# A change to a kernel

A Trainium2 kernel in raw Bass for eight cores. Each change is traced through the code before it is run; then its result is given, and at the end why.

## The inputs

From the reference program:

~~~python
kernel_name = 'mk_prb_d1_jaxref_1024_f42a8c'
def setup_inputs(seed: int = 0):
    np.random.seed(seed)
    _w = jnp.asarray
    def _L0_attn_setup():
        import jax, jax.numpy as jnp
        import numpy as np
        B, T = (4, 2048)
        D_MODEL = 1024
        N_HEADS = 8
        HEAD_DIM = 256
        KV_LRANK = 64
        def _orthogonalize_per_head(w):
            chunks = w.reshape(N_HEADS, HEAD_DIM, D_MODEL)
            def ns(m):
                A = m @ m.T
                Bm = 1.5 * jnp.eye(HEAD_DIM, dtype=m.dtype) - 0.5 * A
                return Bm @ m
            return jax.vmap(ns)(chunks).reshape(w.shape)
        key = jax.random.key(seed)
        ks = jax.random.split(key, 6)
        def lin(k, out_dim, in_dim):
            bound = 1.0 / np.sqrt(in_dim)
            return jax.random.uniform(k, (out_dim, in_dim), jnp.float32, -bound, bound)
        Wq = _orthogonalize_per_head(lin(ks[0], N_HEADS * HEAD_DIM, D_MODEL))
        return {'x': jax.random.normal(ks[1], (B, T, D_MODEL), jnp.float32), 'Wq': Wq, 'Wkv_down': lin(ks[2], KV_LRANK, D_MODEL), 'Wk_up': lin(ks[3], N_HEADS * HEAD_DIM, KV_LRANK), 'Wv_up': lin(ks[4], N_HEADS * HEAD_DIM, KV_LRANK), 'Wo': lin(ks[5], D_MODEL, N_HEADS * HEAD_DIM)}
    _L0_attn_in = _L0_attn_setup()
    def _L0_ffn_setup():
        import jax, jax.numpy as jnp
        import numpy as np
        HIDDEN = 1024
        INNER = 4096
        def _weight_quant(w):
            scale = 1.0 / jnp.clip(jnp.mean(jnp.abs(w)), 1e-05)
            wq = jnp.clip(jnp.round(w * scale), -1.0, 1.0) / scale
            return w + jax.lax.stop_gradient(wq - w)
        def _act_quant(x):
            scale = 127.0 / jnp.clip(jnp.max(jnp.abs(x), axis=-1, keepdims=True), 1e-05)
            xq = jnp.clip(jnp.round(x * scale), -128.0, 127.0) / scale
            return x + jax.lax.stop_gradient(xq - x)
        def _bitlinear(x, w):
            return jnp.einsum('bsi,oi->bso', _act_quant(x), _weight_quant(w))
        key = jax.random.key(seed)
        k0, k1, k2, k3 = jax.random.split(key, 4)
        x = jax.random.normal(k0, (4, 2048, HIDDEN), dtype=jnp.float32)
        w_gate = jax.random.normal(k1, (INNER, HIDDEN), dtype=jnp.float32) / np.sqrt(HIDDEN)
        w_up = jax.random.normal(k2, (INNER, HIDDEN), dtype=jnp.float32) / np.sqrt(HIDDEN)
        w_down = jax.random.normal(k3, (HIDDEN, INNER), dtype=jnp.float32) / np.sqrt(INNER)
        return {'x': x, 'w_gate': w_gate, 'w_up': w_up, 'w_down': w_down}
    _L0_ffn_in = _L0_ffn_setup()
    _d = {
        "L0_attn_x": _L0_attn_in["x"],
        "L0_attn_Wq": _L0_attn_in["Wq"],
        "L0_attn_Wkv_down": _L0_attn_in["Wkv_down"],
        "L0_attn_Wk_up": _L0_attn_in["Wk_up"],
        "L0_attn_Wv_up": _L0_attn_in["Wv_up"],
        "L0_attn_Wo": _L0_attn_in["Wo"],
        "L0_ffn_w_gate": _L0_ffn_in["w_gate"],
        "L0_ffn_w_up": _L0_ffn_in["w_up"],
        "L0_ffn_w_down": _L0_ffn_in["w_down"],
    }
    _x0 = _d["L0_attn_x"]
    _d["L0_attn_x"] = jax.random.normal(jax.random.fold_in(jax.random.key(seed), 1), (8, 4096, 1024), dtype=_x0.dtype)
    del _x0
    return _d
~~~

## The kernel

This version passes the check below. Parts that the changes do not touch are left out, as marked.

~~~python
import numpy as np
import ml_dtypes
import contextlib
import concourse.bass as bass
import concourse.mybir as mybir
from concourse.bass_utils import run_bass_kernel_spmd
F32 = mybir.dt.float32
BF16 = mybir.dt.bfloat16
AF = mybir.ActivationFunctionType
ALU = mybir.AluOpType
AX = mybir.AxisListType
T = 4096
D = 1024
# ... lines 14 to 17 left out
NTC = T // 128
NDC = D // 128
NW = 96
CM = 12582912.0
ISCL = 0.0625
class Tally:
# ... lines 24 to 28 left out
    def up(self, name, by=1):
        self.n += by
        self.seen[name] = self.n
# ... lines 32 to 43 stand in the diff
    plan += [(14 + 2 * r + g, 5, ("wo", r, g)) for r in range(8) for g in range(2)]
    plan += [(17 + 2 * r, 6, ("m", r)) for r in range(8)]
    by_iter = [[e for ti, _, e in sorted(plan) if ti == it] for it in range(PRO)]
    return by_iter
P2_LAG = 64 + 12
POS = 64 * 32 + P2_LAG + 40
def w_at(j):
    return 64 * (j // 3) + (10, 34, 50)[j % 3]
W_AT = {w_at(j): j for j in range(NW)}
def mean_at(s):
    return (666, 1359)[s - 1]
def abs_at(j):
# ... lines 56 to 61 stand in the diff
    for hu in (g // 32 - 1, g // 32):
        if 0 <= hu < 64:
            found += [(hu, kt) for kt in range(32) if 32 * hu + 5 + (kt * 29) // 32 == g]
    return found
def build(known):
# ... lines 67 to 69 left out
    x_d = dram_in("x", [T, D])
# ... lines 71 to 74 left out
    wo_d = dram_in("Wo", [D, DO])
    wg_d = dram_in("Wg", [NI, D])
    wu_d = dram_in("Wu", [NI, D])
    wd_d = dram_in("Wd", [D, NI])
    id_d = dram_in("ident", [128, 128], BF16)
# ... lines 80 to 86 stand in the diff
    wgT_d = dram("wgT_d", [D, NI])
    wuT_d = dram("wuT_d", [D, NI])
    wdT_d = dram("wdT_d", [NI, D])
    tallies = {}
    with contextlib.ExitStack() as ctx:
        def sbuf(n, s, dt):
            return ctx.enter_context(nc.sbuf_tensor(n, s, dt))
        def sig(name):
            t = Tally(ctx.enter_context(nc.semaphore("s_" + name)),
                      None if known is None else known[name])
            tallies[name] = t
            return t
        def sigs(name, n):
            return [sig(f"{name}{i}") for i in range(n)]
        arA = sbuf("arA", [128, 32768], BF16)
        arB = sbuf("arB", [128, 38912], BF16)
        arC = sbuf("arC", [128, 10240], F32)
# ... lines 104 to 110 stand in the diff
        psF = ctx.enter_context(nc.psum_tensor("psF", [128, 4096], F32))
        def bank(i, n=1):
            return psF[:, i * 512:(i + n) * 512]
        def tbank(i):
            return bank(i).bitcast(BF16)
        rsx = smf[:, 0:32]
        rsh = smf[:, 32:64]
        sgall = smf[:, 64:96]
        suall = smf[:, 96:128]
        sdall = smf[:, 128:160]
        abs_acc = smf[:, 160:256]
        bvec = smf[:, 256:260]
        scw = smf[:, 260:263]
        epsv = smf[:, 264:265]
        mu11 = smf[:, 265:266]
        wsum = smf[:, 266:267]
        sdw = smf[:, 270:271]
# ... lines 128 to 137 stand in the diff
        hqt = [arA[:, b * 4096:(b + 1) * 4096] for b in (0, 1)]
        uto = [arA[:, 8192 + b * 512: 8192 + (b + 1) * 512] for b in (0, 1)]
        def qe(qb, p, half):
# ... lines 141 to 146 left out
        pT = [arB[:, 28672 + b * 512: 29184 + b * 512] for b in range(8)]
        wqs = [arB[:, 28672 + b * 2048: 30720 + b * 2048] for b in (0, 1)]
        wot = [arB[:, 32768 + b * 2048: 34816 + b * 2048] for b in (0, 1)]
# ... lines 150 to 165 stand in the diff
        wvu = sw[:, 1024:2048]
        wkv2T = sw[:, 2048:3072]
        wkvn = sw[0:LR, 3072:4096]
# ... lines 169 to 184 stand in the diff
        p_gate, p_up, p_down, p_wo = sig("p_gate"), sig("p_up"), sig("p_down"), sig("p_wo")
# ... lines 186 to 192 stand in the diff
        by_iter = pro_plan()
        uses = [(v_tr, ("wkv",))]
        for it in range(PRO):
# ... lines 196 to 202 stand in the diff
            return 4 + use_of[e] % 4
        pass_w = []
        for slot, (src, cols, dst) in enumerate(((wg_d, D, wgT_d), (wu_d, D, wuT_d), (wd_d, NI, wdT_d))):
            for i in range(32):
                r, cb = divmod(i, cols // 1024)
                pass_w.append((src[r * 128:(r + 1) * 128, cb * 1024:(cb + 1) * 1024],
# ... lines 209 to 219 left out
        misc = [e for g in sorted(misc_at) for e in misc_at[g]]
        misc_before = {e: misc[i - 1] if i else None for i, e in enumerate(misc)}
        def misc_free(e):
# ... lines 223 to 262 stand in the diff
                sp.dma_start(out=rsm[hu % 4], in_=us[hu % 4][d:d + 1, :].rearrange("o (p c) -> o p c", c=4)).then_inc(
                    *d_r1.up(hu, 16))
                sp.wait_ge(*v_rec.at(hu))
                sp.dma_start(out=rec_d[hu, :].rearrange("(p c) -> p c", c=4), in_=rsr[hu % 4]).then_inc(*d_r2.up(hu, 16))
                sp.wait_ge(*d_r2.at(hu))
                if hu >= 4:
                    sp.wait_ge(*g_u.at(hu - 4))
                elif hu == 0:
                    sp.wait_ge(*a_abs.at(31))
                sp.dma_start(out=rbc[hu % 4][u:u + LR, :], in_=rec_d[hu:hu + 1, :].broadcast_to([LR, 512])).then_inc(
# ... lines 273 to 278 stand in the diff
            for i in range(0, 8, 2):
                sp.dma_start(out=arB[:, 0:32768].rearrange("pp (c i) -> pp c i", i=NI)[:, :, i * 512:(i + 1) * 512],
# ... lines 281 to 289 stand in the diff
                if tc >= 2:
                    sp.wait_ge(*p_down.at(tc - 2))
                sp.dma_start(out=hqt[tc % 2].rearrange("pp (c t) -> pp c t", t=128),
                             in_=hqT_d.rearrange("(c pp) t -> pp c t", pp=128)[:, :, tc * 128:(tc + 1) * 128]).then_inc(
                    *d_hqt[tc % 2].up(tc, 16))
            sp.wait_ge(*p_up.at((NTC - 1, 7)))
            sp.wait_ge(*d_hs.at(NTC - 2))
# ... lines 297 to 305 left out
            sp.wait_ge(*d_hs.at(NTC - 1))
            for tc in range(2, NTC):
                hqt_load(tc)
            sp.wait_ge(*d_y[0].at(NTC - 2))
            sp.wait_ge(*d_y[1].at(NTC - 1))
        def tensor_program(pe):
# ... lines 312 to 318 left out
            for dc in range(NDC):
                t = pe.transpose(tbank(4)[:, dc * LR:(dc + 1) * LR], wkvn[:, dc * 128:(dc + 1) * 128], ident[0:LR, 0:LR])
            t.then_inc(*p_tr.up(("wkv",)))
            def turned(e):
                bank_wait(e)
# ... lines 324 to 332 stand in the diff
                else:
                    pe.wait_ge(*a_lat.at(e[1]))
                    for i in range(4):
                        t = pe.transpose(tbank(tb_of(e))[:, i * LR:(i + 1) * LR],
                                         latE[0][0:LR, e[1] * 512 + i * 128: e[1] * 512 + (i + 1) * 128],
                                         ident[0:LR, 0:LR])
                    t.then_inc(*p_tr.up(e))
# ... lines 340 to 342 left out
                t.then_inc(*p_tr.up(e))
# ... lines 344 to 355 left out
            def latents(ts):
                pe.wait_ge(*v_tr.at(("xn", 4 * ts + 3)))
# ... lines 358 to 369 left out
            def outs(r):
                pe.wait_ge(*a_tr.at(("wo", r, 1)))
# ... lines 372 to 382 left out
                m.then_inc(*p_m.up(r))
# ... lines 384 to 393 left out
            pe.wait_ge(*v_tr.at(("xn", 3)))
# ... lines 395 to 398 left out
            pe.wait_ge(*v_own.at(("wsum", 0)))
            pe.matmul(bank(1)[:, 0:1], ones_t[:, :], wsum, start=True, stop=True).then_inc(*p_mean.up(0))
            def shared(e):
# ... lines 402 to 415 left out
                elif e[0] == "mean":
                    pe.wait_ge(*v_own.at(("wsum", e[1])))
                    pe.matmul(bank(7)[:, 0:1], ones_t[:, :], wsum, start=True, stop=True).then_inc(*p_mean.up(e[1]))
                    return
                else:
                    j = e[1]
                    pe.wait_ge(*g_tern.at(j))
# ... lines 423 to 428 stand in the diff
            pe.wait_ge(*v_own.at(("bvec", 0)))
            pe.wait_ge(*a_q.at(1))
            pe.wait_ge(*g_own.at("zero"))
            for g in range(POS):
                g2 = g - P2_LAG
                if 0 <= g2 < 2048:
# ... lines 435 to 439 left out
                    if kt == 0 and half == 0:
                        pe.wait_ge(*a_misc.at(("bias", n)))
# ... lines 442 to 444 left out
                if g % 2 == 0 and g < 2048:
# ... lines 446 to 452 left out
                    if i == 0 and n >= 2:
                        pe.wait_ge(*a_misc.at(("q", n)))
                    for half in range(2):
                        r = half * LR
                        m = pe.matmul(bank(b + half), qe(qb, p, half)[r:r + LR, j * 128:(j + 1) * 128],
                                      latE[half][r:r + LR, c * 512:(c + 1) * 512], start=True, stop=True)
# ... lines 459 to 464 stand in the diff
                        pe.wait_ge(*a_u.at(hu - 1))
# ... lines 466 to 475 stand in the diff
                for i in range(8):
                    t = pe.transpose(tbank(6 + g % 2)[:, i * 128:(i + 1) * 128],
# ... lines 478 to 484 stand in the diff
                    if tc == 0:
                        pe.wait_ge(*d_wg[isl].at(0))
# ... lines 487 to 489 left out
                    if u >= 3:
                        pe.wait_ge(*a_sil.at(u - 3))
# ... lines 492 to 496 left out
                    if tc == 0:
                        pe.wait_ge(*d_wu[isl].at(0))
                    if u >= 3:
                        pe.wait_ge(*v_mul.at(u - 3))
                    for dc in range(NDC):
                        m = pe.matmul(bank(gu), xqt[tc % 2][:, dc * 128:(dc + 1) * 128],
# ... lines 503 to 508 stand in the diff
                inner_turned(NTC - 1, g)
            for tc in range(NTC):
                b = tc % 2
                pe.wait_ge(*d_ut[b].at(tc))
                if tc == 0:
                    pe.wait_ge(*a_sil.at(8 * NTC - 1))
                    pe.wait_ge(*v_mul.at(8 * NTC - 1))
                elif tc == 1:
                    pe.wait_ge(*a_ht.at((NTC - 1, 3)))
                else:
                    pe.wait_ge(*v_y.at(("wo", tc - 2)))
# ... lines 520 to 524 left out
                pe.wait_ge(*d_hqt[b].at(tc))
                if tc >= 2:
                    pe.wait_ge(*v_y.at(("y", tc - 2)))
                for n in range(2):
                    for ic in range(32):
                        if tc == 0 and ic % 8 == 0:
                            pe.wait_ge(*d_wd[n * 4 + ic // 8].at(0))
                        m = pe.matmul(bank(4 * b + n), hqt[b][:, ic * 128:(ic + 1) * 128],
                                      arB[:, ic * D + n * 512: ic * D + (n + 1) * 512], start=(ic == 0), stop=(ic == 31))
                m.then_inc(*p_down.up(tc))
        def vector_program(ve):
            ve.memset(epsv, 1e-5).then_inc(*v_own.up("eps"))
# ... lines 537 to 574 stand in the diff
                                   tbank(4)[:, 0:512].rearrange("pp (c r) -> pp c r", r=LR))
            i.then_inc(*v_tr.up(("wkv",)))
            for it in range(PRO + 1):
                if it < NTC:
# ... lines 579 to 586 stand in the diff
                        ve.wait_ge(*p_tr.at(e))
                        ve.tensor_copy(arA.rearrange("pp (c t) -> pp c t", t=T)[:, :, tc * 128:(tc + 1) * 128],
                                       tbank(tb_of(e)).rearrange("pp (c t) -> pp c t", t=128)).then_inc(*v_tr.up(e))
                    elif e[0] == "ln":
                        ts = e[1]
                        ve.wait_ge(*p_tr.at(e))
# ... lines 593 to 598 left out
                    elif e[0] == "m":
                        r = e[1]
                        ve.wait_ge(*p_m.at(r))
                        ve.tensor_copy(mcat.rearrange("pp (j n) -> pp j n", n=D)[:, :, r * 128:(r + 1) * 128],
                                       bank(0).rearrange("pp (j n) -> pp j n", n=128)).then_inc(*v_m.up(r))
            def mean(s, b):
                ve.wait_ge(*p_mean.at(s))
                ve.tensor_scalar(bvec[:, s:s + 1], bank(b)[:, 0:1], 1.0 / (NI * D), 1e-5, op0=ALU.mult, op1=ALU.max).then_inc(
# ... lines 607 to 616 stand in the diff
            ve.reduce_sum(wsum, abs_acc[:, 0:32], axis=AX.X).then_inc(*v_own.up(("wsum", 0)))
            mean(0, 1)
            def sums_inverse(hu):
# ... lines 620 to 622 left out
                ve.reciprocal(rsr[hu % 4], rsm[hu % 4]).then_inc(*v_rec.up(hu))
            for g in range(POS):
                for s in (1, 2):
                    if g == mean_at(s) - 20:
                        ve.wait_ge(*a_abs.at(32 * s + 31))
                        ve.reduce_sum(wsum, abs_acc[:, 32 * s: 32 * s + 32], axis=AX.X).then_inc(*v_own.up(("wsum", s)))
# ... lines 629 to 633 left out
                if g % 2 == 0 and g < 2048:
# ... lines 635 to 638 left out
                    ve.tensor_reduce(mx[n % 2].rearrange("pp (x c) -> pp c x", c=8)[:, c, j * 2: j * 2 + 2],
                                     bank((k1 % 2) * 2, 2).rearrange("pp (h k) -> pp h k", h=2), axis=AX.X,
                                     op=ALU.max).then_inc(*v_max.up(k1))
                    if i == 31:
                        ve.wait_ge(*v_max.at(k1))
                        if n >= 2:
# ... lines 645 to 650 stand in the diff
                ve.wait_ge(*v_own.at(("hmax", tc, 3)))
                ve.tensor_reduce(s[0], hacc[b], axis=AX.X, op=ALU.max).then_inc(*v_own.up(("hm", tc)))
                ve.wait_ge(*v_own.at(("hm", tc)))
                ve.tensor_scalar(s[1], s[0], suall[:, tc:tc + 1], 1e-5, op0=ALU.mult, op1=ALU.max).then_inc(
                    *v_own.up(("hclip", tc)))
                ve.wait_ge(*v_own.at(("hclip", tc)))
                ve.tensor_scalar(rsh[:, tc:tc + 1], s[1], 1.0 / 127.0, None, op0=ALU.mult)
                ve.reciprocal(s[2], s[1]).then_inc(*v_own.up(("hr", tc)))
                ve.wait_ge(*v_own.at(("hr", tc)))
                if tc >= 2:
                    ve.wait_ge(*a_th.at((tc - 2, 3)))
                ve.tensor_scalar(sxv[b], s[2], 127.0, suall[:, tc:tc + 1], op0=ALU.mult, op1=ALU.mult).then_inc(
                    *v_hs.up(tc))
            def inner_out(tc, k):
                ve.wait_ge(*a_th.at((tc, k)))
                if tc >= 1:
                    ve.wait_ge(*p_tr.at(("hq", tc - 1, k)))
                ve.tensor_scalar(hq[:, k * 1024:(k + 1) * 1024], h32[tc % 2][:, k * 1024:(k + 1) * 1024], -CM, None,
                                 op0=ALU.add).then_inc(*v_hq.up((tc, k)))
            for tc in range(NTC):
                b = tc % 2
                for isl in range(8):
# ... lines 673 to 685 stand in the diff
                if tc == 0:
                    sums_inverse(63)
# ... lines 688 to 690 left out
            ve.tensor_scalar(sdall, rsh, sdw, None, op0=ALU.mult).then_inc(*v_own.up("sd"))
            ve.wait_ge(*v_own.at("sd"))
            for tc in range(NTC):
# ... lines 694 to 698 left out
                ve.tensor_tensor(out32[b], bank(4 * b + 2, 2), x4[b], op=ALU.add).then_inc(*v_y.up(("wo", tc)))
                ve.wait_ge(*v_y.at(("wo", tc)))
                ve.wait_ge(*p_down.at(tc))
                ve.scalar_tensor_tensor(out32[b], bank(4 * b, 2), sdall[:, tc:tc + 1], out32[b],
                                        op0=ALU.mult, op1=ALU.add).then_inc(*v_y.up(("y", tc)))
        def scalar_program(ac):
            def queries_out(n, b):
                qb, p = divmod(n, 4)
                ac.activation(qe(qb, p, 0)[0:LR, :], bank(b)[0:LR, :], AF.Copy)
# ... lines 708 to 718 stand in the diff
                        ac.wait_ge(*v_own.at(("rstd", it - 2)))
                    ac.activation(st[it % 2][0], mv[it % 3][:, 1:2], AF.Sqrt, bias=epsv, scale=1.0).then_inc(
                        *a_sd.up(it))
                if 1 <= it <= NTC:
                    tc = it - 1
                    b = tc % 2
# ... lines 725 to 731 stand in the diff
                        h = e[1]
                        o = (h % 4) * 128 + (h // 4) * LR
                        ac.wait_ge(*p_w.at(h))
                        ac.activation(wpT.rearrange("pp (c r) -> pp c r", r=512)[:, :, o:o + LR],
                                      bank(0).rearrange("pp (c r) -> pp c r", r=LR), AF.Copy, scale=ISCL).then_inc(
                            *a_w.up(h))
                    elif e[0] == "lat":
                        ts = e[1]
                        ac.wait_ge(*p_lat.at(ts))
                        for half in range(2):
# ... lines 742 to 753 stand in the diff
                        if r >= 2 and g == 0:
                            ac.wait_ge(*p_m.at(r - 2))
                        ac.activation(wot[r % 2][:, g * 1024:(g + 1) * 1024], tbank(tb_of(e)), AF.Copy).then_inc(
                            *a_tr.up(e))
                for j in range(it, min(it + 1, 32)):
                    ac.wait_ge(*d_wa[j % 3].at(j))
                    ac.activation(wsa[j % 3], wsa[j % 3], AF.Abs, accum_out=abs_acc[:, j:j + 1]).then_inc(*a_abs.up(j))
# ... lines 761 to 765 left out
            def shared_out(e):
                ac.wait_ge(*p_misc.at(e))
                if e[0] == "q":
                    i = queries_out(e[1], 7)
                elif e[0] == "bias":
                    qb, p = divmod(e[1], 4)
                    for half in range(2):
                        r = LR * (1 - half)
                        i = ac.activation(qe(qb, p, half)[r:r + 1, :], bank(7)[r:r + 1, :], AF.Copy)
                else:
# ... lines 776 to 785 stand in the diff
                    ac.wait_ge(*p_s2.at(g2))
                    if g2 >= 8:
                        ac.wait_ge(*p_pv.at(divmod(g2 - 8, 32)))
                    elif g2 == 0:
                        ac.wait_ge(*p_w.at(NH - 1))
                    ac.activation(pT[g2 % 8], bank(4 + g2 % 2), AF.Exp).then_inc(*a_exp.up(g2))
                if g in ABS_AT:
                    j = ABS_AT[g]
                    ac.wait_ge(*d_we[j % 2].at(j))
                    ac.activation(wse[j % 2], wse[j % 2], AF.Abs, accum_out=abs_acc[:, j:j + 1]).then_inc(*a_abs.up(j))
# ... lines 796 to 799 left out
                if r == 0 and 0 <= hu < 64:
                    ac.wait_ge(*p_pv.at((hu, 31)))
# ... lines 802 to 810 stand in the diff
                        ac.wait_ge(*p_misc.at(("q", 31)))
                        ac.wait_ge(*d_ws[0].at(30))
# ... lines 813 to 823 left out
            def inner_round(tc, k):
# ... lines 825 to 828 left out
                ac.activation(sl, sl, AF.Copy, bias=CM, scale=sxv[b]).then_inc(*a_th.up((tc, k)))
            def inner_turned_out(tc, g):
                ac.wait_ge(*p_tr.at(("hq", tc, g)))
                if tc >= 1:
                    ac.wait_ge(*d_hs.at(tc - 1))
                elif g == 0:
                    ac.wait_ge(*d_ws[0].at(94))
                    ac.wait_ge(*d_ws[1].at(95))
                ac.activation(p1b[:, g * 1024:(g + 1) * 1024], tbank(6 + g % 2), AF.Copy).then_inc(*a_ht.up((tc, g)))
            ac.wait_ge(*g_tern.at(NW - 1))
            for tc in range(NTC):
# ... lines 840 to 848 stand in the diff
                        if isl >= 5:
                            inner_turned_out(tc - 1, isl - 5)
# ... lines 851 to 856 left out
            ac.wait_ge(*p_up.at((NTC - 1, 7)))
# ... lines 858 to 863 left out
        def gpsimd_program(gp):
# ... lines 865 to 875 left out
            def wo_load(r):
                if r >= 1:
                    gp.wait_ge(*p_tr.at(("wo", r - 1, 1)))
# ... lines 879 to 882 left out
            def wg_load(j):
                if j >= 3:
                    gp.wait_ge(*a_abs.at(j - 3))
                gp.dma_start(out=wsa[j % 3], in_=pass_w[j][0]).then_inc(*d_wa[j % 3].up(j, 16))
# ... lines 887 to 899 left out
            for it in range(NTC):
                if it + 3 < 32:
                    wg_load(it + 3)
                if 2 + it < NH:
                    wq_load(2 + it)
                r, odd = divmod(it - 14, 2)
                if not odd and 1 <= r < 8:
                    wo_load(r)
            def w_load(j):
# ... lines 909 to 915 stand in the diff
                gp.wait_ge(*a_misc.at(("w", j)))
                gp.dma_start(out=pass_w[j][1], in_=wts[j % 2].rearrange("pp (c t) -> pp c t", t=128)).then_inc(
                    *d_ws[j % 2].up(j, 16))
            def ternary(j):
# ... lines 920 to 922 left out
                if j == 0:
                    gp.wait_ge(*p_m.at(7))
                else:
                    gp.wait_ge(*g_tern.at(j - 1))
# ... lines 927 to 929 left out
                if j % 32 == 0:
                    gp.wait_ge(*v_own.at(("thr", slot)))
                gp.tensor_scalar(wlo[0], wsb[j % 3], scw[:, slot:slot + 1], -0.5, op0=ALU.mult, op1=ALU.is_lt)
                gp.tensor_scalar(wlo[1], wsb[j % 3], bvec[:, slot:slot + 1], None, op0=ALU.is_gt).then_inc(
                    *g_own.up(("sides", j)))
                gp.wait_ge(*g_own.at(("sides", j)))
                if j >= 2:
                    gp.wait_ge(*p_misc.at(("w", j - 2)))
                gp.tensor_tensor(wtr[b], wlo[1], wlo[0], op=ALU.subtract).then_inc(*g_tern.up(j))
            def a_load(j):
                if j >= 34:
                    gp.wait_ge(*a_abs.at(j - 2))
                gp.dma_start(out=wse[j % 2], in_=pass_w[j][0]).then_inc(*d_we[j % 2].up(j, 16))
            def head_end(hu):
# ... lines 944 to 948 left out
                gp.wait_ge(*g_tern.at(max(j for j in range(NW) if w_at(j) - 10 <= 32 * hu + HEAD_AT)))
                if half == 0 and n >= 2:
                    gp.wait_ge(*d_u[n % 2].at(n - 2))
                gp.tensor_tensor(ub[n % 2][u:u + LR, :], us[hu % 4][u:u + LR, :], rbc[hu % 4][u:u + LR, :],
                                 op=ALU.mult).then_inc(*g_u.up(hu))
                if half == 1:
                    u_store(n)
            def u_store(n):
                qb, p = divmod(n, 4)
                gp.wait_ge(*g_u.at(2 * n + 1))
                gp.dma_start(out=u_d[p * 128:(p + 1) * 128, qb * 512:(qb + 1) * 512], in_=ub[n % 2]).then_inc(
# ... lines 960 to 966 stand in the diff
                if g in ABS_AT and ABS_AT[g] + 1 < NW:
                    a_load(ABS_AT[g] + 1)
                if g + 10 in W_AT and 3 <= W_AT[g + 10] + 2 < NW:
# ... lines 970 to 981 left out
            for tc in range(NTC):
                b = tc % 2
                if tc == 0:
                    gp.wait_ge(*p_up.at((NTC - 1, 7)))
                    gp.wait_ge(*d_u[0].at(30))
                    gp.wait_ge(*d_u[1].at(31))
# ... lines 988 to 993 left out
                if tc >= 2:
                    gp.wait_ge(*v_y.at(("wo", tc - 2)))
                elif tc == 0:
                    gp.wait_ge(*v_hq.at((NTC - 1, 3)))
                gp.dma_start(out=x4[b], in_=x_d[tc * 128:(tc + 1) * 128, :]).then_inc(*d_x4[b].up(tc, 16))
# ... lines 999 to 1022 left out
def kernel(L0_attn_x, L0_attn_Wq, L0_attn_Wkv_down, L0_attn_Wk_up,
# ... lines 1024 to 1026 left out
    ident = np.eye(128, dtype=ml_dtypes.bfloat16)
# ... lines 1028 to 1041 left out
    return np.stack([np.asarray(r["y"], dtype=np.float32) for r in res.results],
                    axis=0)
~~~

## The check

Each version is built for the chip and then run in the instruction-level simulator with its race detector on. The run must end, and the outputs must be finite and agree with the reference within bounds. A version can fail by a data race, a semaphore race, a deadlock, NaN or inf, wrong values, a read of memory that it has not written, or a refusal by the build. The simulator fills memory that was never written with NaN and refuses most reads of bytes that still belong to an earlier tile.

## Change 1, to the kernel above

~~~diff
--- before.py
+++ after.py
@@ -32,12 +32,11 @@
         return self.sem, by
     def at(self, name):
         return self.sem, 1 if self.known is None else self.known[name]
-PRO = NTC + 10
+PRO = NTC + 6
 def lat_iter(ts):
     return max(4 * ts + 6, 10 + ts)
 def pro_plan():
-    plan = [(tc + 4, 0, ("xq", tc)) for tc in range(NTC)]
-    plan += [(tc + 1, 1, ("xn", tc)) for tc in range(NTC)]
+    plan = [(tc + 1, 1, ("xn", tc)) for tc in range(NTC)]
     plan += [(h + 1, 2, ("w", h)) for h in range(NH)]
     plan += [(lat_iter(ts), 3, ("lat", ts)) for ts in range(8)]
     plan += [(lat_iter(ts) + 2, 4, ("ln", ts)) for ts in range(8)]
@@ -56,6 +55,7 @@
     return 18 * (j - 32) + (6 if j < 64 else 24)
 ABS_AT = {abs_at(j): j for j in range(32, NW)}
 HEAD_AT = P2_LAG + 62
+XQ_AT = POS - 22
 WG_AT = {1900 + 4 * i: i for i in range(8)}
 def pv_units(g):
     found = []
@@ -80,7 +80,6 @@
     y_d = nc.dram_tensor("y", [T, D], F32, kind="ExternalOutput").ap()
     def dram(name, shape, dt=BF16):
         return nc.dram_tensor(name, shape, dt, kind="Internal").ap()
-    xqT_d = dram("xqT_d", [D, T])
     hqT_d = dram("hqT_d", [NI, T])
     u_d = dram("u_d", [512, T])
     rec_d = dram("rec_d", [64, 512], F32)
@@ -104,7 +103,7 @@
         sw = sbuf("sw", [128, 4096], BF16)
         mcat = sbuf("mcat", [128, 4096], BF16)
         p1b = sbuf("p1b", [128, 4096], BF16)
-        smf = sbuf("smf", [128, 520], F32)
+        smf = sbuf("smf", [128, 588], F32)
         ones_t = sbuf("ones_t", [128, 128], F32)
         ident = sbuf("identsb", [128, 128], BF16)
         negm = sbuf("negm", [128, 16], BF16)
@@ -128,10 +127,14 @@
         st = [[smf[:, 272 + 16 * b + i: 273 + 16 * b + i] for i in range(16)] for b in range(2)]
         bn6 = [smf[:, 304 + 16 * b: 316 + 16 * b] for b in range(2)]
         mv = [smf[:, 336 + 2 * b: 338 + 2 * b] for b in range(3)]
+        sxx = [smf[:, 586 + b: 587 + b] for b in range(2)]
         sxv = [smf[:, 344 + b: 345 + b] for b in range(2)]
         hacc = [smf[:, 348 + 4 * b: 352 + 4 * b] for b in range(2)]
         mx = [smf[:, 360 + 64 * b: 424 + 64 * b] for b in range(2)]
         rsm = [smf[:, 488 + 4 * b: 492 + 4 * b] for b in range(4)]
+        rstd = smf[:, 520:552]
+        nmean = smf[:, 552:584]
+        bfull = smf[:, 584:586]
         rsr = [smf[:, 504 + 4 * b: 508 + 4 * b] for b in range(4)]
         def xnT(dc, t0, n):
             return arA[:, dc * T + t0: dc * T + t0 + n]
@@ -150,16 +153,15 @@
         won = arB[:, 36864:38912]
         xqt = [arB[:, 32768 + b * 1024: 33792 + b * 1024] for b in (0, 1)]
         hq = arB[:, 34816:38912]
-        xst = [arC[:, b * 1024:(b + 1) * 1024] for b in range(3)]
-        xn32 = [arC[:, 3072 + b * 1024: 4096 + b * 1024] for b in range(3)]
+        xst = [arC[:, b * 1024:(b + 1) * 1024] for b in range(5)]
         wsa = [arC[:, 6144 + b * 1024: 7168 + b * 1024] for b in range(3)]
-        xqs = [arC[:, 9216 + b * 512: 9728 + b * 512].bitcast(BF16) for b in (0, 1)]
         wsb = [arC[:, b * 1024:(b + 1) * 1024] for b in range(3)]
         wse = [arC[:, 3072 + b * 5120: 4096 + b * 5120] for b in (0, 1)]
         us = [arC[:, 4096 + b * 512: 4608 + b * 512] for b in range(4)]
         rbc = [arC[:, 6144 + b * 512: 6656 + b * 512] for b in range(4)]
         h32 = [arC[:, b * 4096:(b + 1) * 4096] for b in (0, 1)]
-        sil = [arC[:, 8192 + b * 512: 8704 + b * 512] for b in range(4)]
+        sil = [arC[:, 8192 + b * 512: 8704 + b * 512] for b in range(3)]
+        xqr = arC[:, 9728:10240].bitcast(BF16)
         x4 = [arC[:, b * 1024:(b + 1) * 1024] for b in (0, 1)]
         out32 = [arC[:, 2048 + b * 1024: 3072 + b * 1024] for b in (0, 1)]
         wku = sw[:, 0:1024]
@@ -169,16 +171,16 @@
         wlo = [sw[:, b * 1024:(b + 1) * 1024] for b in (0, 1)]
         ub = [sw[:, 2048 + b * 512: 2560 + b * 512] for b in (0, 1)]
         xnb = [p1b[:, b * 1024:(b + 1) * 1024] for b in (0, 1)]
-        xq = [p1b[:, 2048 + b * 1024: 3072 + b * 1024] for b in (0, 1)]
+        xf = [sw[:, b * 2048:(b + 1) * 2048].bitcast(F32) for b in (0, 1)]
         wtr = [p1b[:, b * 1024:(b + 1) * 1024] for b in (0, 1)]
         wts = [p1b[:, 2048 + b * 1024: 3072 + b * 1024] for b in (0, 1)]
         d_id, d_wkv, d_up = sig("id"), sig("wkv"), sig("up")
         d_wq, d_won = sigs("wq", 2), sig("won")
-        d_x, d_xq, d_wa = sigs("x", 3), sigs("xq", 2), sigs("wa", 3)
+        d_x, d_wa = sigs("x", 5), sigs("wa", 3)
         d_we, d_r1, d_r2, d_r3 = sigs("we", 2), sig("r1"), sig("r2"), sig("r3")
         d_u, d_wb, d_ws = sigs("u", 2), sigs("wb", 3), sigs("ws", 2)
         d_wg, d_wu, d_wd = sigs("wg", 8), sigs("wu", 8), sigs("wd", 8)
-        d_xqt, d_hs, d_hqt, d_ut = sigs("xqt", 2), sig("hs"), sigs("hqt", 2), sigs("ut", 2)
+        d_xf, d_hs, d_hqt, d_ut = sigs("xf", 2), sig("hs"), sigs("hqt", 2), sigs("ut", 2)
         d_x4, d_y = sigs("x4", 2), sigs("y", 2)
         p_tr, p_w, p_lat, p_q, p_m = sig("p_tr"), sig("p_w"), sig("p_lat"), sig("p_q"), sig("p_m")
         p_mean, p_s1, p_s2, p_pv, p_misc = sig("p_mean"), sig("p_s1"), sig("p_s2"), sig("p_pv"), sig("p_misc")
@@ -186,7 +188,7 @@
         v_own, v_nrm, v_xq, v_tr, v_m = sig("v_own"), sig("v_nrm"), sig("v_xq"), sig("v_tr"), sig("v_m")
         v_max, v_negm, v_rec = sig("v_max"), sig("v_negm"), sig("v_rec")
         v_mul, v_hs, v_hq, v_y = sig("v_mul"), sig("v_hs"), sig("v_hq"), sig("v_y")
-        a_sd, a_xnb, a_tq, a_abs, a_tr = sig("a_sd"), sig("a_xnb"), sig("a_tq"), sig("a_abs"), sig("a_tr")
+        a_sd, a_xnb, a_tq, a_xt, a_abs, a_tr = sig("a_sd"), sig("a_xnb"), sig("a_tq"), sig("a_xt"), sig("a_abs"), sig("a_tr")
         a_w, a_lat, a_q, a_exp, a_misc = sig("a_w"), sig("a_lat"), sig("a_q"), sig("a_exp"), sig("a_misc")
         a_sil, a_th, a_ht, a_u = sig("a_sil"), sig("a_th"), sig("a_ht"), sig("a_u")
         g_own, g_tern, g_u = sig("g_own"), sig("g_tern"), sig("g_u")
@@ -196,7 +198,7 @@
             for e in by_iter[it]:
                 if e[0] in ("xn", "ln"):
                     uses.append((v_tr, e))
-                elif e[0] in ("xq", "wo"):
+                elif e[0] == "wo":
                     uses.append((a_tr, e))
         use_of = {e: u for u, (_, e) in enumerate(uses)}
         def tb_of(e):
@@ -223,40 +225,19 @@
             return v_own.at(("bvec", e[1])) if e[0] == "mean" else a_misc.at(e)
         def sync_program(sp):
             sp.dma_start(out=ident[:], in_=id_d).then_inc(*d_id.up(0, 16))
-            def x_load(tc):
-                if tc >= 3:
-                    sp.wait_ge(*v_nrm.at(("xn32", tc - 3)))
-                    sp.wait_ge(*a_xnb.at(tc - 3))
-                sp.dma_start(out=xst[tc % 3][:, :], in_=x_d[tc * 128:(tc + 1) * 128, :]).then_inc(
-                    *d_x[tc % 3].up(tc, 16))
-            def xq_store(tc):
-                sp.wait_ge(*a_tr.at(("xq", tc)))
-                sp.dma_start(out=xqT_d.rearrange("(c pp) t -> pp c t", pp=128)[:, :, tc * 128:(tc + 1) * 128],
-                             in_=xqs[tc % 2].rearrange("pp (c t) -> pp c t", t=128)).then_inc(*d_xq[tc % 2].up(tc, 16))
-            for tc in range(3):
-                x_load(tc)
             for tc in range(NTC):
-                if tc + 3 < NTC:
-                    x_load(tc + 3)
-                if tc >= 3:
-                    xq_store(tc - 3)
-            for tc in range(NTC - 3, NTC):
-                xq_store(tc)
-            def xqt_load(tc):
+                if tc >= 5:
+                    sp.wait_ge(*a_xnb.at(tc - 5))
+                sp.dma_start(out=xst[tc % 5][:, :], in_=x_d[tc * 128:(tc + 1) * 128, :]).then_inc(
+                    *d_x[tc % 5].up(tc, 16))
+            def xf_load(tc):
                 if tc >= 2:
-                    sp.wait_ge(*p_up.at((tc - 2, 7)))
-                sp.dma_start(out=xqt[tc % 2].rearrange("pp (c t) -> pp c t", t=128),
-                             in_=xqT_d.rearrange("(c pp) t -> pp c t", pp=128)[:, :, tc * 128:(tc + 1) * 128]).then_inc(
-                    *d_xqt[tc % 2].up(tc, 16))
+                    sp.wait_ge(*v_xq.at(tc - 2))
+                sp.dma_start(out=xf[tc % 2], in_=x_d[tc * 128:(tc + 1) * 128, :]).then_inc(*d_xf[tc % 2].up(tc, 16))
             def hq_store(tc):
                 sp.wait_ge(*a_ht.at((tc, 3)))
                 sp.dma_start(out=hqT_d.rearrange("(c pp) t -> pp c t", pp=128)[:, :, tc * 128:(tc + 1) * 128],
                              in_=p1b.rearrange("pp (c t) -> pp c t", t=128)).then_inc(*d_hs.up(tc, 16))
-            sp.wait_ge(*d_xq[0].at(NTC - 2))
-            sp.wait_ge(*d_xq[1].at(NTC - 1))
-            sp.wait_ge(*p_m.at(7))
-            xqt_load(0)
-            xqt_load(1)
             def sums_round(hu):
                 u, d = (hu % 2) * LR, (1 - hu % 2) * LR
                 sp.wait_ge(*a_u.at(hu))
@@ -273,6 +254,8 @@
                     *d_r3.up(hu, 16))
             for hu in range(63):
                 sums_round(hu)
+            sp.wait_ge(*g_tern.at(NW - 1))
+            xf_load(0)
             sp.wait_ge(*p_pv.at((63, 31)))
             sp.wait_ge(*d_ws[0].at(62))
             sp.wait_ge(*d_ws[1].at(63))
@@ -281,9 +264,12 @@
                              in_=wuT_d.rearrange("(c pp) i -> pp c i", pp=128)[:, :, i * 512:(i + 1) * 512]).then_inc(
                     *d_wu[i].up(0, 16))
             sums_round(63)
+            sp.wait_ge(*d_u[0].at(30))
+            sp.wait_ge(*d_u[1].at(31))
+            xf_load(1)
             for tc in range(NTC):
                 if tc + 2 < NTC:
-                    xqt_load(tc + 2)
+                    xf_load(tc + 2)
                 if tc >= 1:
                     hq_store(tc - 1)
             def hqt_load(tc):
@@ -324,9 +310,6 @@
                 if e[0] == "xn":
                     src, n = xnb[e[1] % 2], 8
                     pe.wait_ge(*a_xnb.at(e[1]))
-                elif e[0] == "xq":
-                    src, n = xq[e[1] % 2], 8
-                    pe.wait_ge(*v_xq.at(e[1]))
                 elif e[0] == "wo":
                     src, n = won[:, e[2] * 1024:(e[2] + 1) * 1024], 8
                     pe.wait_ge(*d_won.at(e[1]))
@@ -423,6 +406,19 @@
                     for i in range(8):
                         m = pe.transpose(tbank(7)[:, i * 128:(i + 1) * 128], wtr[j % 2][:, i * 128:(i + 1) * 128], ident[:])
                 m.then_inc(*p_misc.up(e))
+            def rows_turned(tc, b):
+                if tc == 0:
+                    pe.wait_ge(*a_misc.at(misc[-1]))
+                elif tc == 1:
+                    pe.wait_ge(*a_u.at(63))
+                elif tc == 2:
+                    pe.wait_ge(*a_xt.at(1))
+                else:
+                    pe.wait_ge(*a_ht.at((tc - 3, 2)))
+                pe.wait_ge(*v_xq.at(tc))
+                for i in range(8):
+                    t = pe.transpose(tbank(b)[:, i * 128:(i + 1) * 128], xqr[:, i * 128:(i + 1) * 128], ident[:])
+                t.then_inc(*p_tr.up(("xq", tc)))
             for own, name in uses[-4:]:
                 pe.wait_ge(*own.at(name))
             pe.wait_ge(*v_m.at(7))
@@ -459,6 +455,8 @@
                     m.then_inc(*p_s1.up(k1))
                 for e in misc_at.get(g, []):
                     shared(e)
+                if g == XQ_AT:
+                    rows_turned(0, 7)
                 for hu, kt in pv_units(g2):
                     pe.wait_ge(*a_exp.at(32 * hu + kt))
                     if kt == 0 and hu > 0:
@@ -466,10 +464,10 @@
                     pe.matmul(bank(6), latV[hu % 2][:, kt, :], pT[(32 * hu + kt) % 8],
                               start=(kt == 0), stop=(kt == 31)).then_inc(*p_pv.up((hu, kt)))
             def inner_turned(tc, g):
-                if tc == 0 and g == 0:
-                    pe.wait_ge(*a_u.at(63))
+                if g == 0 and tc < NTC - 1:
+                    pe.wait_ge(*a_xt.at(tc + 2 if tc + 2 < NTC else NTC - 1))
                 elif tc == 0 and g == 1:
-                    pe.wait_ge(*a_misc.at(misc[-1]))
+                    pe.wait_ge(*a_xt.at(0))
                 else:
                     pe.wait_ge(*a_ht.at((tc, g - 2) if g >= 2 else (tc - 1, g + 2)))
                 pe.wait_ge(*v_hq.at((tc, g)))
@@ -478,7 +476,7 @@
                                      hq[:, (g * 8 + i) * 128:(g * 8 + i + 1) * 128], ident[:])
                 t.then_inc(*p_tr.up(("hq", tc, g)))
             for tc in range(NTC):
-                pe.wait_ge(*d_xqt[tc % 2].at(tc))
+                pe.wait_ge(*a_xt.at(tc))
                 for isl in range(8):
                     u = 8 * tc + isl
                     gg, gu = u % 3, 3 + u % 3
@@ -503,6 +501,8 @@
                                       arB[:, dc * NI + isl * 512: dc * NI + (isl + 1) * 512],
                                       start=(dc == 0), stop=(dc == NDC - 1))
                     m.then_inc(*p_up.up((tc, isl)))
+                    if isl == 3 and tc + 1 < NTC:
+                        rows_turned(tc + 1, 6)
                     if tc >= 1 and isl >= 4:
                         inner_turned(tc - 1, isl - 4)
             for g in range(4):
@@ -537,38 +537,17 @@
             ve.memset(ones_t[:, :], 1.0).then_inc(*v_own.up("ones"))
             def stats(tc):
                 b = tc % 2
-                ve.wait_ge(*d_x[tc % 3].at(tc))
-                ve.bn_stats(bn6[b][:, 0:6], xst[tc % 3][:, 0:512])
-                ve.bn_stats(bn6[b][:, 6:12], xst[tc % 3][:, 512:1024]).then_inc(*v_own.up(("bn", tc)))
+                ve.wait_ge(*d_x[tc % 5].at(tc))
+                ve.bn_stats(bn6[b][:, 0:6], xst[tc % 5][:, 0:512])
+                ve.bn_stats(bn6[b][:, 6:12], xst[tc % 5][:, 512:1024]).then_inc(*v_own.up(("bn", tc)))
                 ve.wait_ge(*v_own.at(("bn", tc)))
                 ve.bn_aggr(mv[tc % 3], bn6[b]).then_inc(*v_nrm.up(("mv", tc)))
             def normal(tc):
-                b = tc % 2
-                s = st[b]
                 ve.wait_ge(*a_sd.at(tc))
-                ve.reciprocal(s[1], s[0]).then_inc(*v_own.up(("rstd", tc)))
+                ve.reciprocal(rstd[:, tc:tc + 1], st[tc % 2][0]).then_inc(*v_own.up(("rstd", tc)))
                 ve.wait_ge(*v_own.at(("rstd", tc)))
-                ve.tensor_scalar(s[2], mv[tc % 3][:, 0:1], s[1], -1.0, op0=ALU.mult, op1=ALU.mult).then_inc(
-                    *v_nrm.up(("nm", tc)))
-                ve.wait_ge(*v_nrm.at(("nm", tc)))
-                ve.tensor_scalar(xn32[tc % 3], xst[tc % 3], s[1], s[2], op0=ALU.mult, op1=ALU.add).then_inc(
-                    *v_nrm.up(("xn32", tc)))
-                ve.wait_ge(*v_nrm.at(("xn32", tc)))
-                ve.tensor_reduce(s[3], xn32[tc % 3], axis=AX.X, op=ALU.max, apply_absolute_value=True).then_inc(
-                    *v_own.up(("amax", tc)))
-                ve.wait_ge(*v_own.at(("amax", tc)))
-                ve.tensor_scalar(s[4], s[3], 1e-5, None, op0=ALU.max).then_inc(*v_own.up(("clip", tc)))
-                ve.wait_ge(*v_own.at(("clip", tc)))
-                ve.tensor_scalar(rsx[:, tc:tc + 1], s[4], 1.0 / 127.0, None, op0=ALU.mult)
-                ve.reciprocal(s[5], s[4]).then_inc(*v_own.up(("ra", tc)))
-                ve.wait_ge(*v_own.at(("ra", tc)))
-                ve.tensor_scalar(sxv[b], s[5], 127.0, None, op0=ALU.mult).then_inc(*v_nrm.up(("sx", tc)))
-            def rounded(tc):
-                b = tc % 2
-                ve.wait_ge(*a_tq.at(tc))
-                if tc >= 2:
-                    ve.wait_ge(*p_tr.at(("xq", tc - 2)))
-                ve.tensor_scalar(xq[b], xn32[tc % 3], -CM, None, op0=ALU.add).then_inc(*v_xq.up(tc))
+                ve.tensor_scalar(nmean[:, tc:tc + 1], mv[tc % 3][:, 0:1], rstd[:, tc:tc + 1], -1.0, op0=ALU.mult,
+                                 op1=ALU.mult).then_inc(*v_nrm.up(("nm", tc)))
             ve.wait_ge(*p_tr.at(("wkv",)))
             for o in (0, LR):
                 i = ve.tensor_copy(wkv2T.rearrange("pp (c r) -> pp c r", r=128)[:, :, o:o + LR],
@@ -579,8 +558,6 @@
                     stats(it)
                 if 1 <= it <= NTC:
                     normal(it - 1)
-                if 3 <= it <= NTC + 2:
-                    rounded(it - 3)
                 for e in by_iter[it - 1] if it else []:
                     if e[0] == "xn":
                         tc = e[1]
@@ -607,10 +584,7 @@
                     *v_own.up(("bvec", s)))
                 ve.wait_ge(*v_own.at(("bvec", s)))
                 ve.reciprocal(scw[:, s:s + 1], bvec[:, s:s + 1])
-                if s < 2:
-                    ve.tensor_scalar((sgall, suall)[s], rsx, bvec[:, s:s + 1], None, op0=ALU.mult).then_inc(*v_own.up(("sc", s)))
-                else:
-                    ve.tensor_copy(sdw, bvec[:, 2:3]).then_inc(*v_own.up(("sc", s)))
+                ve.tensor_copy(bfull[:, s:s + 1] if s < 2 else sdw, bvec[:, s:s + 1]).then_inc(*v_own.up(("sc", s)))
                 ve.wait_ge(*v_own.at(("sc", s)))
                 ve.tensor_scalar(bvec[:, s:s + 1], bvec[:, s:s + 1], 0.5, None, op0=ALU.mult).then_inc(*v_own.up(("thr", s)))
             ve.wait_ge(*a_abs.at(31))
@@ -645,6 +619,30 @@
                             ve.wait_ge(*p_misc.at(("bias", n - 2)))
                         ve.tensor_reduce(negm[:, (n % 2) * 8:(n % 2) * 8 + 8], mx[n % 2].rearrange("pp (x c) -> pp x c", c=8),
                                          axis=AX.X, op=ALU.max, negate=True).then_inc(*v_negm.up(n))
+            def rows_scaled(tc):
+                b = tc % 2
+                s = st[b]
+                ve.wait_ge(*d_xf[b].at(tc))
+                ve.tensor_scalar(xf[b], xf[b], rstd[:, tc:tc + 1], nmean[:, tc:tc + 1], op0=ALU.mult, op1=ALU.add).then_inc(
+                    *v_nrm.up(("xn32", tc)))
+                ve.wait_ge(*v_nrm.at(("xn32", tc)))
+                ve.tensor_reduce(s[3], xf[b], axis=AX.X, op=ALU.max, apply_absolute_value=True).then_inc(*v_own.up(("amax", tc)))
+                ve.wait_ge(*v_own.at(("amax", tc)))
+                ve.tensor_scalar(s[4], s[3], 1e-5, None, op0=ALU.max).then_inc(*v_own.up(("clip", tc)))
+                ve.wait_ge(*v_own.at(("clip", tc)))
+                ve.tensor_scalar(rsx[:, tc:tc + 1], s[4], 1.0 / 127.0, None, op0=ALU.mult)
+                ve.reciprocal(s[5], s[4]).then_inc(*v_own.up(("ra", tc)))
+                ve.wait_ge(*v_own.at(("ra", tc)))
+                ve.tensor_scalar(sgall[:, tc:tc + 1], rsx[:, tc:tc + 1], bfull[:, 0:1], None, op0=ALU.mult)
+                ve.tensor_scalar(suall[:, tc:tc + 1], rsx[:, tc:tc + 1], bfull[:, 1:2], None, op0=ALU.mult)
+                ve.tensor_scalar(sxx[b], s[5], 127.0, None, op0=ALU.mult).then_inc(*v_nrm.up(("sx", tc)))
+            def rows_rounded(tc):
+                ve.wait_ge(*a_tq.at(tc))
+                if tc >= 1:
+                    ve.wait_ge(*p_tr.at(("xq", tc - 1)))
+                ve.tensor_scalar(xqr, xf[tc % 2], -CM, None, op0=ALU.add).then_inc(*v_xq.up(tc))
+            rows_scaled(0)
+            rows_rounded(0)
             def scaled(tc):
                 b = tc % 2
                 s = st[b]
@@ -673,13 +671,17 @@
                     u = 8 * tc + isl
                     ve.wait_ge(*a_sil.at(u))
                     ve.wait_ge(*p_up.at((tc, isl)))
-                    ve.tensor_tensor(h32[b][:, isl * 512:(isl + 1) * 512], bank(3 + u % 3), sil[u % 4],
+                    ve.tensor_tensor(h32[b][:, isl * 512:(isl + 1) * 512], bank(3 + u % 3), sil[u % 3],
                                      op=ALU.mult).then_inc(*v_mul.up(u))
                     if isl % 2 == 1:
                         k = isl // 2
                         ve.wait_ge(*v_mul.at(u))
                         ve.tensor_reduce(hacc[b][:, k:k + 1], h32[b][:, k * 1024:(k + 1) * 1024], axis=AX.X,
                                          op=ALU.max, apply_absolute_value=True).then_inc(*v_own.up(("hmax", tc, k)))
+                    if tc + 1 < NTC and isl == 0:
+                        rows_scaled(tc + 1)
+                    if tc + 1 < NTC and isl == 2:
+                        rows_rounded(tc + 1)
                     if tc >= 1 and 3 <= isl < 7:
                         inner_out(tc - 1, isl - 3)
                 scaled(tc)
@@ -708,11 +710,6 @@
                 return ac.activation(qe(qb, p, 1)[LR:128, :], bank(b)[LR:128, :], AF.Copy)
             ac.wait_ge(*v_own.at("eps"))
             for it in range(PRO + 1):
-                if 2 <= it <= NTC + 1:
-                    tc = it - 2
-                    b = tc % 2
-                    ac.wait_ge(*v_nrm.at(("sx", tc)))
-                    ac.activation(xn32[tc % 3], xn32[tc % 3], AF.Copy, bias=CM, scale=sxv[b]).then_inc(*a_tq.up(tc))
                 if it < NTC:
                     ac.wait_ge(*v_nrm.at(("mv", it)))
                     if it >= 2:
@@ -725,7 +722,7 @@
                     ac.wait_ge(*v_nrm.at(("nm", tc)))
                     if tc >= 2:
                         ac.wait_ge(*p_tr.at(("xn", tc - 2)))
-                    ac.activation(xnb[b], xst[tc % 3], AF.Identity, bias=st[b][2], scale=st[b][1]).then_inc(
+                    ac.activation(xnb[b], xst[tc % 5], AF.Identity, bias=nmean[:, tc:tc + 1], scale=rstd[:, tc:tc + 1]).then_inc(
                         *a_xnb.up(tc))
                 for e in by_iter[it - 1] if it else []:
                     if e[0] == "w":
@@ -742,12 +739,6 @@
                             r = half * LR
                             i = ac.activation(latE[half][r:r + LR, ts * 512:(ts + 1) * 512], bank(1)[r:r + LR, :], AF.Copy)
                         i.then_inc(*a_lat.up(ts))
-                    elif e[0] == "xq":
-                        tc = e[1]
-                        ac.wait_ge(*p_tr.at(e))
-                        if tc >= 2:
-                            ac.wait_ge(*d_xq[tc % 2].at(tc - 2))
-                        ac.activation(xqs[tc % 2], tbank(tb_of(e)), AF.Copy).then_inc(*a_tr.up(e))
                     elif e[0] == "wo":
                         _, r, g = e
                         ac.wait_ge(*p_tr.at(e))
@@ -776,10 +767,19 @@
                     j = e[1]
                     if j >= 2:
                         ac.wait_ge(*d_ws[j % 2].at(j - 2))
-                    elif j == 0:
-                        ac.wait_ge(*p_tr.at(("xq", NTC - 1)))
                     i = ac.activation(wts[j % 2], tbank(7), AF.Copy)
                 i.then_inc(*a_misc.up(e))
+            def rows_round(tc):
+                b = tc % 2
+                ac.wait_ge(*v_nrm.at(("sx", tc)))
+                ac.activation(xf[b], xf[b], AF.Copy, bias=CM, scale=sxx[b]).then_inc(*a_tq.up(tc))
+            def rows_turned_out(tc, bk):
+                ac.wait_ge(*p_tr.at(("xq", tc)))
+                if tc == 0:
+                    ac.wait_ge(*p_m.at(7))
+                elif tc >= 2:
+                    ac.wait_ge(*p_up.at((tc - 2, 7)))
+                ac.activation(xqt[tc % 2], tbank(bk), AF.Copy).then_inc(*a_xt.up(tc))
             for g in range(POS):
                 g2 = g - P2_LAG
                 if 0 <= g2 < 2048:
@@ -802,9 +802,11 @@
                     if hu >= 4:
                         ac.wait_ge(*d_r1.at(hu - 4))
                         ac.wait_ge(*g_u.at(hu - 4))
-                    elif hu == 0:
-                        ac.wait_ge(*v_xq.at(NTC - 1))
                     ac.activation(us[hu % 4], bank(6), AF.Copy).then_inc(*a_u.up(hu))
+                if g == XQ_AT - 20:
+                    rows_round(0)
+                if g == XQ_AT + 3:
+                    rows_turned_out(0, 7)
                 if g in WG_AT:
                     i = WG_AT[g]
                     if i == 0:
@@ -840,9 +842,13 @@
                 for isl in range(8):
                     u = 8 * tc + isl
                     ac.wait_ge(*p_gate.at(u))
-                    if u >= 4:
-                        ac.wait_ge(*v_mul.at(u - 4))
-                    ac.activation(sil[u % 4], bank(u % 3), AF.Silu, scale=sgall[:, tc:tc + 1]).then_inc(*a_sil.up(u))
+                    if u >= 3:
+                        ac.wait_ge(*v_mul.at(u - 3))
+                    ac.activation(sil[u % 3], bank(u % 3), AF.Silu, scale=sgall[:, tc:tc + 1]).then_inc(*a_sil.up(u))
+                    if tc + 1 < NTC and isl == 1:
+                        rows_round(tc + 1)
+                    if tc + 1 < NTC and isl == 4:
+                        rows_turned_out(tc + 1, 6)
                     if tc >= 1:
                         if 2 <= isl < 6:
                             inner_round(tc - 1, isl - 2)
@@ -909,7 +915,6 @@
                 if j >= 3:
                     gp.wait_ge(*g_tern.at(j - 3))
                 else:
-                    gp.wait_ge(*v_nrm.at(("xn32", NTC - 1)))
                     gp.wait_ge(*a_xnb.at(NTC - 1))
                 gp.dma_start(out=wsb[j % 3], in_=pass_w[j][0]).then_inc(*d_wb[j % 3].up(j, 16))
             def w_store(j):
@@ -960,7 +965,6 @@
                     *d_u[n % 2].up(n, 16))
             for j in range(3):
                 w_load(j)
-            gp.wait_ge(*v_xq.at(NTC - 1))
             gp.wait_ge(*a_abs.at(31))
             a_load(32)
             for g in range(POS):
~~~

### Trace

1. The diff in order.
- `PRO` goes from 42 to 38, and the `xq` entries leave `pro_plan`.
- `XQ_AT = POS - 22`. `POS` is 2048+76+40 = 2164, so `XQ_AT` is 2142.
- `xqT_d` is removed, and `smf` grows from 520 to 588 columns for `rstd`, `nmean`, `bfull` and `sxx`.
- `xst` has 5 slots; `xn32` and `xqs` go; `sil` has 3 slots; `xqr` is arC 9728:10240; `xf` is two float32 views of `sw`.
- Semaphores: `d_x` 5, `d_xf` 2, `a_xt` new; `d_xq` and `d_xqt` gone.
- Sync: x loads are gated by `a_xnb`; `xf_load(0)` follows round 62 and `xf_load(1)` follows round 63.
- Tensor: `rows_turned`, with new waits in `inner_turned`.
- Vector: `normal` is shortened; `rows_scaled` and `rows_rounded` are new; `mean` copies to `bfull`.
- Scalar: `rows_round` and `rows_turned_out` are new; the `sil` index is modulo 3.
- GpSimd: two waits on prologue values are dropped.

2. Small columns. `rsr` ends at 504+16 = 520. Then come `rstd` 520:552, `nmean` 552:584, `bfull` 584:586 and `sxx` 586:588. Nothing overlaps. Growth is 272 bytes per partition. `bfull` is written in `mean(0)` and `mean(1)`, and `rows_scaled` comes later on Vector with a wait on `("sc", s)` in between, so it is written before it is read.

3. arC in the prologue. Do `xst[3]` (3072:4096) and `xst[4]` (4096:5120) collide with `wse[0]` and `us`? `a_load(32)` waits `a_abs.at(31)`, which Scalar issues at it=31. The last user of slot 3 is tc=28, whose `a_xnb` is at it=29. ScalarE is strict FIFO by the Trainium skill's PSUM page, so `a_abs` at 31 covers it. `a_xnb` waits on `nm`, which follows the statistics, so the Vector read is covered too. `w_load` waits `a_xnb.at(NTC - 1)`. The dropped waits guarded `xn32`, which no longer exists.

4. Memory of the new tiles. `xf[0]` is sw 0:2048, the bytes of `wlo`; `sp.wait_ge(*g_tern.at(NW - 1))` covers their last reads. `xf[1]` is sw 2048:4096, which includes the bytes of `ub`; the waits on `d_u[0].at(30)` and `d_u[1].at(31)` cover the stores. `xqr` lies past `sil[2]` (9216:9728). `xqt` slots overlap `wot`, and `rows_turned_out(0, 7)` waits `p_m.at(7)`. No clash of bytes shows.

5. Banks 6 and 7. `rows_turned(0,7)` waits for the last misc copy. `rows_turned(1,6)` waits `a_u.at(63)`, `rows_turned(2,6)` waits `a_xt.at(1)`, and `rows_turned(3,6)` waits `a_ht((0,2))`; each names the previous reader of bank 6. At the end, `inner_turned(30, 0)` waits only `a_xt.at(31)`, while the previous reader is the copy for (29,2), which Scalar issues at tc=30, isl 7. Is that a conflict? The Tensor program also waits `v_hq.at((30, 0))`; that comes after `a_th((30,0))`, issued by Scalar at tc=31, isl 2, later than the copy in a strict FIFO queue. It is ordered.

6. First row tile. Vector leaves its position loop and runs `rows_scaled(0)`, which waits `d_xf[0]`. Sync issues that load after `sums_round(62)` and `g_tern.at(95)`. Scalar waits for `sx(0)` at g = 2122. Round 62 needs `a_u(62)`; its last product is at g2 = 32*62+5+28 = 2017, so g = 2093. The line placing that copy is left out, so whether it precedes 2122 cannot be read exactly. `sums_inverse(62)` lies in left-out lines likewise. Nothing printed blocks tile 0.

7. Second row tile. Vector at tc=0, isl=0 runs the product, then
`if tc + 1 < NTC and isl == 0: rows_scaled(tc + 1)`,
whose first line is `ve.wait_ge(*d_xf[b].at(tc))` with tc=1 and b=1. So Vector stops until `xf_load(1)` has landed. What does Sync need before issuing it? In order:
`sums_round(63)`, `sp.wait_ge(*d_u[0].at(30))`, `sp.wait_ge(*d_u[1].at(31))`, `xf_load(1)`.
Inside `sums_round(63)` stands `sp.wait_ge(*v_rec.at(hu))` with hu=63. Who raises it?

8. `v_rec` is raised in `sums_inverse` by `ve.reciprocal(rsr[hu % 4], rsm[hu % 4]).then_inc(*v_rec.up(hu))`. For 63 the printed call is in the Vector main loop, after the whole isl loop and after `scaled(tc)`:
`if tc == 0:` / `sums_inverse(63)`.
Could the left-out lines 629 to 633 also raise 63 earlier? `Tally.up` stores `self.seen[name] = self.n`, so the last call under a name sets the value that `at` returns, and the printed call is the later one. The value that Sync waits for thus needs this instruction either way.

9. The cycle closes. Vector at tc=0, isl=0 waits for `d_xf[1]`. Sync cannot issue that load before `v_rec.at(63)`. Vector raises `v_rec(63)` only after isl 7 of tc=0 and `scaled(0)`, which lie behind its own wait in program order. The later wait on `d_u[1].at(31)` leans on the same round, through `g_u(63)`. Before the change, Vector had no wait on such a load at isl=0; the statistics were finished in the prologue and `xqt_load(1)` came before the rounds.

10. Can another queue break it? `xf_load(1)` is issued by Sync alone and `sums_inverse` runs on Vector alone. Neither timing nor order of arrival matters. Scalar then stops in `rows_round(1)` at isl=1 for `sx(1)`, and Tensor soon after for `a_sil` and `v_mul`.

11. Remaining places. `sil` at 3 slots waits `v_mul.at(u - 3)`, the reader of the same slot. `sxx[b]` is rewritten two tiles later, after `rows_rounded` has waited `a_tq`. All new compute operands are SBUF-to-SBUF Vector and Scalar forms, or bf16 transposes with Scalar reading PSUM; none looks illegal.

12. Weighing. Memory, banks and shapes close on the printed lines. The one finding is a circular wait between Sync and Vector, met on every schedule at the first slice of the first feed-forward tile, before any output exists. No race found comes ahead of it. The forecast is that the run never ends.

Verdict before the run: it deadlocks (chance of passing: 3 in 100).

### Result

The version deadlocked.

~~~text
DeadlockException: Deadlock detected!
simulate(): machine quiescent with 5 timeline(s) still parked — deadlock:
  Core 0: DVE waits for SP, SP waits for DVE.
  Core 0: DVE is stuck at I-26094 (EventSemaphore, just before kernel.py:626): s_xf1 (Sem151) is 0 and must be >= 16. SP I-562 (DMACopy, kernel.py:236) would add 16, but comes 7 instructions after I-555, where SP is stuck; 15 more instructions would add to it.
  Core 0: SP is stuck at I-555 (EventSemaphore, just before kernel.py:247): s_v_rec (Sem182) is 63 and must be >= 64. DVE I-26150 (Reciprocal, kernel.py:597) would add 1, but comes 56 instructions after I-26094, where DVE is stuck.
  Core 0: ACT is stuck at I-35890 (EventSemaphore, just before kernel.py:775): s_v_nrm (Sem176) is 66 and must be >= 68. DVE I-26095 (TensorScalarPtr, kernel.py:626) would add 1, but comes 1 instruction after I-26094, where DVE is stuck; 61 more instructions would add to it.
  Core 0: PE is stuck at I-14719 (EventSemaphore, just before kernel.py:420): s_v_xq (Sem177) is 1 and must be >= 2. DVE I-26117 (TensorScalarPtr, kernel.py:643) would add 1, but comes 23 instructions after I-26094, where DVE is stuck; 30 more instructions would add to it.
  Core 0: PL is stuck at I-39074 (EventSemaphore, just before kernel.py:957): s_r3 (Sem118) is 1008 and must be >= 1024. SP I-559 (DMACopy, kernel.py:253) would add 16, but comes 4 instructions after I-555, where SP is stuck.
~~~

## Trying a fix

Steps 7 to 9 found this cycle: DVE waits for `s_xf1` >= 16, SP for `s_v_rec` >= 64. With `xf[1]` in the bytes of `ub`, `sums_inverse(63)` must precede `rows_scaled(1)`; `xf_load(1)` cannot move ahead there, since `ub` in its bytes needs round 63. The old place keeps a `g_u.at(63)` wait before `h32[1]` reuses `rbc`.

~~~diff
--- before.py
+++ after.py
@@ -644,4 +644,5 @@
             rows_scaled(0)
             rows_rounded(0)
+            sums_inverse(63)
             def scaled(tc):
                 b = tc % 2
@@ -687,5 +688,5 @@
                 scaled(tc)
                 if tc == 0:
-                    sums_inverse(63)
+                    ve.wait_ge(*g_u.at(63))
                     ve.wait_ge(*g_u.at(63))
             for k in range(4):
~~~

Round 63 needs only `a_u(63)` and work already released by `rows_rounded(0)`, so Vector can serve it before the first slice; GpSimd then finishes `g_u(63)`, the stores land and Sync issues `xf_load(1)`. The count of `v_rec` is unchanged. The risk is a fault in later tiles that the deadlock hid, or an unprinted wait in `sums_inverse`; the printed waits on banks 6 and 7, `xf` and `xqr` appear to close, so a pass is likely. Chance of passing: 86 in 100.

The patched version passed the check.

The run confirms that the patch cures the cycle; the patched version was not run on a chip. `sums_inverse(63)` just before `rows_scaled(1)` at `isl == 0` would also do, by the printed lines. The `g_u.at(63)` wait that the patch adds doubles the line already below it; it was not tested alone and adds no order: Vector's wait for `xf_load(1)` already lies behind `d_u[1].at(31)`, hence behind `g_u(63)`.

## Why change 1 failed

The deciding rule, from the code and the message, is that a queue cannot pass its own unmet wait. Before the change, no wait of Vector's in the first tile led to a load that stood behind round 63, so `sums_inverse(63)` could come after the first tile. A chip would likely hang too (not run): the Trainium skill's page on debugging hangs names unsatisfiable semaphore waits as a cause.

The trace in hindsight. The forecast was right. Steps 7 to 9 decided it, and they hold.

Step 10 is false in "Tensor soon after for `a_sil` and `v_mul`": for u=3 those waits need only `a_sil(0)` and `v_mul(0)`, both met, and Tensor parks in `rows_turned(1, 6)` with `s_v_xq` at 1, needing 2.

Step 3 is false in "The dropped waits guarded `xn32`": the one in `w_load` guarded Vector's read of the old `xst`, arC 0:3072, the bytes of `wsb`, and not `xn32`, which lay at 3072:6144; its conclusion stands, since `a_xnb` follows `nm`.

Step 6 leaned on left-out lines; `s_v_rec` 63 and `s_v_xq` 1 settle that round 62's inverse and tile 0 went through. Step 8's doubt over unseen lines closes with I-26150. The pass of the patched version bears out that no second fault lay behind the cycle in the simulator.

To carry over. When a load is moved behind another stage's waits to reuse that stage's buffer, follow those waits to the instruction that meets them and check that it does not stand behind the load's own consumer on one queue.
